# A change to a kernel

A Trainium2 kernel in Tile for eight cores. Each change is traced through the code before it is run; then its result is given, and at the end why.

## The inputs

From the reference program:

~~~python
kernel_name = 'mk_xattn_ffn_d1_seqx_r8_694b48'
~~~

The reference program's inputs, by name, type and shape, before any split over the cores:

~~~text
x: bfloat16 [8, 256, 128]
ctx_2048: bfloat16 [8, 512, 256]
L0_xattn_w_qkv: bfloat16 [384, 128]
L0_xattn_w_proj: bfloat16 [128, 128]
L0_xattn_b_proj: bfloat16 [128]
L0_ffn_conf_w: bfloat16 [8, 128]
L0_ffn_conf_b: bfloat16 [8]
L0_ffn_gate_w: bfloat16 [8, 512, 128]
L0_ffn_up_w: bfloat16 [8, 512, 128]
L0_ffn_down_w: bfloat16 [8, 128, 512]
L0_ffn_wealth: bfloat16 [8]
~~~

## The kernel

This version passes the check below.

~~~python
from concourse import bass, mybir
from concourse.masks import make_identity
F32 = mybir.dt.float32
BF = mybir.dt.bfloat16
ACT = mybir.ActivationFunctionType
ALU = mybir.AluOpType
AX = mybir.AxisListType
ENG = mybir.EngineType
SAFE = 60.0
GROUPS = [list(range(8))]
def input_shard_spec():
    d = ("core_a", "core_b", "hbm")
    return {
        "x": (d, None, None),
        "ctx_2048": (d, None, None),
        "L0_ffn_gate_w": (d, None, None),
        "L0_ffn_up_w": (d, None, None),
        "L0_ffn_down_w": (d, None, None),
    }
def kernel(tc, ins, outs):
    nc = tc.nc
    out = outs[0]
    x, ctx = ins["x"], ins["ctx_2048"]
    NI = 2
    with (
        tc.sbuf_pool(name="const", bufs=1) as cp,
        tc.sbuf_pool(name="work", bufs=3) as wp,
        tc.sbuf_pool(name="pexp", bufs=12) as pp,
        tc.psum_pool(name="psS", bufs=3) as psS,
        tc.psum_pool(name="psA", bufs=2) as psA,
    ):
        x_sb = cp.tile([128, 2, 128], BF, name="x_sb")
        wq_sb = cp.tile([128, 3, 128], BF, name="wq_sb")
        ctx_sb = cp.tile([128, 4, 256], BF, name="ctx_sb")
        nc.sync.dma_start(out=x_sb[:, 0, :], in_=x[0, 0:128, :])
        nc.sync.dma_start(out=wq_sb[:], in_=ins["L0_xattn_w_qkv"][:, :].rearrange("(t p) c -> p t c", p=128))
        nc.sync.dma_start(out=ctx_sb[:], in_=ctx[0].rearrange("(t p) c -> p t c", p=128))
        nc.sync.dma_start(out=x_sb[:, 1, :], in_=x[0, 128:256, :])
        gw_sb = cp.tile([128, 4, 128], BF, name="gw_sb")
        uw_sb = cp.tile([128, 4, 128], BF, name="uw_sb")
        dw_sb = cp.tile([128, 512], BF, name="dw_sb")
        nc.sync.dma_start(out=gw_sb[:], in_=ins["L0_ffn_gate_w"][0].rearrange("(t p) c -> p t c", p=128))
        nc.sync.dma_start(out=uw_sb[:], in_=ins["L0_ffn_up_w"][0].rearrange("(t p) c -> p t c", p=128))
        nc.sync.dma_start(out=dw_sb[:], in_=ins["L0_ffn_down_w"][0])
        wp_sb = cp.tile([128, 128], BF, name="wp_sb")
        nc.sync.dma_start(out=wp_sb[:], in_=ins["L0_xattn_w_proj"][:, :])
        cw_sb = cp.tile([8, 128], BF, name="cw_sb")
        nc.sync.dma_start(out=cw_sb[:], in_=ins["L0_ffn_conf_w"][:, :])
        bp_sb = cp.tile([128, 128], BF, name="bp_sb")
        nc.sync.dma_start(out=bp_sb[:], in_=ins["L0_xattn_b_proj"][:].partition_broadcast(128))
        cb_sb = cp.tile([128, 8], BF, name="cb_sb")
        nc.sync.dma_start(out=cb_sb[:], in_=ins["L0_ffn_conf_b"][:].partition_broadcast(128))
        we_sb = cp.tile([128, 8], BF, name="we_sb")
        nc.sync.dma_start(out=we_sb[:], in_=ins["L0_ffn_wealth"][:].partition_broadcast(128))
        with tc.manual_schedule(engines={ENG.PE, ENG.Activation, ENG.DVE, ENG.Pool}):
            ident = cp.tile([128, 128], BF, name="ident")
            maskf = cp.tile([128, 16, 128], BF, name="maskf")
            msk = cp.tile([128, 16], BF, name="msk")
            warm = cp.tile([128, 512], BF, name="warm")
            epst = cp.tile([128, 1], F32, name="epst")
            neghalf = cp.tile([128, 1], F32, name="neghalf")
            vx = cp.tile([128, 6, 16, 9], BF, name="vx")
            iota8 = cp.tile([128, 8], F32, name="iota8")
            nc.vector.memset(warm[:], 0.0)
            nc.vector.memset(epst[:], 1e-5)
            nc.gpsimd.memset(msk[:], 1.0)
            nc.gpsimd.affine_select(out=msk[:], in_=msk[:], pattern=[[-8, 16]], base=0, channel_multiplier=1, compare_op=ALU.is_ge, fill=0.0)
            nc.gpsimd.affine_select(out=msk[:], in_=msk[:], pattern=[[8, 16]], base=7, channel_multiplier=-1, compare_op=ALU.is_ge, fill=0.0)
            def mask_piece(i):
                nc.vector.tensor_copy(out=maskf[:, i * 4:i * 4 + 4, :], in_=msk[:, i * 4:i * 4 + 4].unsqueeze(2).to_broadcast([128, 4, 128]))
            make_identity(nc, ident[:])
            nc.gpsimd.memset(neghalf[:], -0.5)
            nc.gpsimd.memset(vx[:, :, :, 8:9], 1.0)
            nc.gpsimd.iota(iota8[:], pattern=[[1, 8]], base=0, channel_multiplier=0, allow_small_or_imprecise_dtypes=True)
            def ln_stats(src, tag, act=False, mid=()):
                mid = list(mid)
                st = wp.tile([128, 6], F32, name="st", tag="st" + tag)
                mv = wp.tile([128, 2], F32, name="mv", tag="mv" + tag)
                rs = wp.tile([128, 1], F32, name="rs", tag="rs" + tag)
                nc.vector.bn_stats(out=st[:], in_=src)
                if mid:
                    mid.pop(0)()
                nc.vector.bn_aggr(out=mv[:], in_=st[:])
                if act:
                    nc.scalar.activation(out=rs[:], in_=mv[:, 1:2], func=ACT.Sqrt, bias=epst[:])
                    if mid:
                        mid.pop(0)()
                    nc.vector.reciprocal(out=rs[:], in_=rs[:])
                else:
                    nc.vector.tensor_scalar(out=mv[:, 1:2], in0=mv[:, 1:2], scalar1=1e-5, scalar2=None, op0=ALU.add)
                    nc.gpsimd.tensor_tensor(out=rs[:], in0=mv[:, 1:2], in1=neghalf[:], op=ALU.pow)
                    if mid:
                        mid.pop(0)()
                return mv, rs
            def ln_apply(src, dst, mv, rs):
                nc.vector.tensor_scalar(out=dst, in0=src, scalar1=mv[:, 0:1], scalar2=rs[:], op0=ALU.subtract, op1=ALU.mult)
            xn = cp.tile([128, 2, 128], BF, name="xn")
            wqT = cp.tile([128, 3, 128], BF, name="wqT")
            kT = cp.tile([128, 768], BF, name="kT")
            xnT = cp.tile([128, 256], BF, name="xnT")
            qT = cp.tile([128, 256], BF, name="qT")
            qblk = cp.tile([128, 2, 16, 128], BF, name="qblk")
            def warm_up(n):
                ps = psS.tile([128, 2, 512], F32, name="wps", tag="s")
                for i in range(n):
                    nc.tensor.matmul(ps[:, 0, :], warm[:, 0:128], warm[:], start=True, stop=True)
            def xn_transpose(t):
                ps = psA.tile([128, 128], BF, name="pst", tag="a")
                nc.tensor.transpose(ps[:], xn[:, t, :], ident[:])
                nc.vector.tensor_copy(out=xnT[:, t * 128:(t + 1) * 128], in_=ps[:])
            def q_proj(t):
                qk = psA.tile([128, 128], F32, name="qk", tag="a")
                nc.tensor.matmul(qk[:], wqT[:, 0, :], xnT[:, t * 128:(t + 1) * 128], start=True, stop=True)
                nc.vector.tensor_copy(out=qT[:, t * 128:(t + 1) * 128], in_=qk[:])
            def q_block(t, hq, eng):
                eng.tensor_tensor(
                    out=qblk[:, t, hq * 4:hq * 4 + 4, :],
                    in0=qT[:, t * 128:(t + 1) * 128].unsqueeze(1).to_broadcast([128, 4, 128]),
                    in1=maskf[:, hq * 4:hq * 4 + 4, :], op=ALU.mult)
            NOP = lambda: None
            warm_up(6)
            mask_piece(0)
            mask_piece(1)
            mv0, rs0 = ln_stats(x_sb[:, 0, :], "a", True, mid=[NOP, lambda: mask_piece(2)])
            nc.scalar.preload_act_table_set("exp_and_others")
            ln_apply(x_sb[:, 0, :], xn[:, 0, :], mv0, rs0)
            ps = psS.tile([128, 3, 128], BF, name="pst", tag="s")
            for t in range(3):
                nc.tensor.transpose(ps[:, t, :], wq_sb[:, t, :], ident[:])
            nc.vector.tensor_copy(out=wqT[:, 0, :], in_=ps[:, 0, :])
            mask_piece(3)
            xn_transpose(0)
            mv1, rs1 = ln_stats(x_sb[:, 1, :], "a", False)
            psk = psS.tile([128, 4, 128], BF, name="pst", tag="s")
            for t in range(4):
                nc.tensor.transpose(psk[:, t, :], ctx_sb[:, t, 0:128], ident[:])
            nc.scalar.copy(out=kT[:, 0:512], in_=psk[:].rearrange("p a b -> p (a b)"))
            nc.scalar.copy(out=wqT[:, 1:3, :], in_=ps[:, 1:3, :])
            q_proj(0)
            nc.gpsimd.tensor_copy(out=vx[:, 0:4, :, 0:8], in_=ctx_sb[:, :, 128:256].rearrange("p t (h d) -> p t h d", d=8))
            SC = 8 ** -0.5
            x1 = cp.tile([128, 2, 128], F32, name="x1")
            x2 = cp.tile([128, 2, 128], BF, name="x2")
            x2T = cp.tile([128, 256], BF, name="x2T")
            comb = cp.tile([128, 2, 8], F32, name="comb")
            xb = cp.tile([128, 2, 128], F32, name="xb")
            ob = cp.tile([128, 2, 128], BF, name="ob")
            wT = cp.tile([128, 12, 128], BF, name="wT")
            wall = cp.tile([128, 8, 12, 128], BF, name="wall")
            wpT = cp.tile([128, 128], BF, name="wpT")
            cwT = cp.tile([128, 8], BF, name="cwT")
            def s_unit(t, j, mid=None, split=False):
                sp = psS.tile([128, 2, 512], F32, name="sp", tag="s")
                pe = pp.tile([128, 2, 4, 128], BF, name="pe", tag="pe")
                for b in range(2):
                    u = 2 * j + b
                    kt, hq = u // 4, u % 4
                    if mid:
                        mid(hq)
                    nc.tensor.matmul(sp[:, b, :], kT[:, kt * 128:(kt + 1) * 128],
                                     qblk[:, t, hq * 4:hq * 4 + 4, :].rearrange("p a b -> p (a b)"), start=True, stop=True)
                    if split:
                        nc.scalar.activation(out=pe[:, b].rearrange("p b c -> p (b c)"), in_=sp[:, b], func=ACT.Exp, scale=SC)
                if not split:
                    nc.scalar.activation(out=pe[:].rearrange("p a b c -> p a (b c)"), in_=sp[:], func=ACT.Exp, scale=SC)
                return pe
            def pv_unit(o, pe, j):
                for b in range(2):
                    u = 2 * j + b
                    kt, hq = u // 4, u % 4
                    for hh in range(4):
                        h = hq * 4 + hh
                        nc.tensor.matmul(o[:, h, :], pe[:, b, hh, :], vx[:, kt, h, :],
                                         start=(u == 0 and hh == 0), stop=(kt == 5), skip_group_check=True)
            def self_x():
                xn_transpose(1)
            def self_kq():
                qk = psA.tile([128, 2, 256], F32, name="qk", tag="a")
                nc.tensor.matmul(qk[:, 0, :], wqT[:, 1, :], xnT[:], start=True, stop=True)
                nc.tensor.matmul(qk[:, 1, 0:128], wqT[:, 0, :], xnT[:, 128:256], start=True, stop=True)
                nc.vector.tensor_copy(out=kT[:, 512:768], in_=qk[:, 0, :])
                nc.vector.tensor_copy(out=qT[:, 128:256], in_=qk[:, 1, 0:128])
            def self_v():
                vs = psA.tile([128, 2, 128], F32, name="vs", tag="a")
                for t in range(2):
                    nc.tensor.matmul(vs[:, t, :], xnT[:, t * 128:(t + 1) * 128], wqT[:, 2, :], start=True, stop=True)
                nc.vector.tensor_copy(out=vx[:, 4:6, :, 0:8], in_=vs[:].rearrange("p t (h d) -> p t h d", d=8))
            def wtrans(j):
                srcw = (gw_sb, uw_sb, dw_sb)[j]
                ps = psA.tile([128, 4, 128], BF, name="pst", tag="a")
                for t in range(4):
                    s = srcw[:, t, :] if j < 2 else srcw[:, t * 128:(t + 1) * 128]
                    nc.tensor.transpose(ps[:, t, :], s, ident[:])
                nc.vector.tensor_copy(out=wT[:, j * 4:j * 4 + 4, :], in_=ps[:])
            def wgather():
                with tc.collective(replica_groups=GROUPS, shared_outs=[wall[:]], sems=1) as cc:
                    cc.remote_dma_broadcast_einops(
                        wall[:].rearrange("p r a b -> p r (a b)"), wT[:].rearrange("p a b -> p (a b)"), remote_sem=cc.sems[0], repeat="R p f -> S p R f")
                    cc.wait_inc(cc.sems[0], 16, acquire=[wall[:]])
            def small_trans():
                ps = psA.tile([128, 2, 128], BF, name="pst", tag="a")
                nc.tensor.transpose(ps[:, 0, :], wp_sb[:], ident[:])
                nc.tensor.transpose(ps[:, 1, 0:8], cw_sb[:], ident[0:8, 0:8])
                nc.vector.tensor_copy(out=wpT[:], in_=ps[:, 0, :])
                nc.vector.tensor_copy(out=cwT[:], in_=ps[:, 1, 0:8])
                for t in range(2):
                    nc.gpsimd.tensor_tensor(out=xb[:, t, :], in0=x_sb[:, t, :], in1=bp_sb[:], op=ALU.add)
            def chain(t, o):
                S = {}
                def c0():
                    rd = wp.tile([128, 16], F32, name="rd")
                    nc.vector.reciprocal(out=rd[:], in_=o[:, :, 8])
                    a = wp.tile([128, 16, 8], BF, name="a")
                    nc.vector.tensor_tensor(out=a[:], in0=o[:, :, 0:8], in1=rd[:].unsqueeze(2).to_broadcast([128, 16, 8]), op=ALU.mult)
                    ps = psA.tile([128, 128], BF, name="pst", tag="a")
                    nc.tensor.transpose(ps[:], a[:].rearrange("p h d -> p (h d)"), ident[:])
                    S["aT"] = aT = wp.tile([128, 128], BF, name="aT")
                    nc.vector.tensor_copy(out=aT[:], in_=ps[:])
                def c1():
                    pj = psA.tile([128, 128], F32, name="pj", tag="a")
                    nc.tensor.matmul(pj[:], aT_fb[:, t * 128:(t + 1) * 128], wpT[:], start=True, stop=False)
                    nc.tensor.matmul(pj[:], S["aT"][:], wpT[:], start=False, stop=True)
                    nc.vector.tensor_tensor(out=x1[:, t, :], in0=pj[:], in1=xb[:, t, :], op=ALU.add)
                    mv, rs = ln_stats(x1[:, t, :], "b")
                    ln_apply(x1[:, t, :], x2[:, t, :], mv, rs)
                def c2():
                    ps = psA.tile([128, 128], BF, name="pst", tag="a")
                    nc.tensor.transpose(ps[:], x2[:, t, :], ident[:])
                    nc.vector.tensor_copy(out=x2T[:, t * 128:(t + 1) * 128], in_=ps[:])
                def c3():
                    lg = psA.tile([128, 8], F32, name="lg", tag="a")
                    nc.tensor.matmul(lg[:], x2T[:, t * 128:(t + 1) * 128], cwT[:], start=True, stop=True)
                    S["z"] = z = wp.tile([128, 8], F32, name="z")
                    nc.vector.tensor_tensor(out=z[:], in0=lg[:], in1=cb_sb[:], op=ALU.add)
                    nc.scalar.activation(out=z[:], in_=z[:], func=ACT.Tanh, scale=0.5)
                def c4():
                    z = S["z"]
                    nc.vector.tensor_scalar(out=z[:], in0=z[:], scalar1=0.5, scalar2=0.5, op0=ALU.mult, op1=ALU.add)
                    nc.vector.tensor_tensor(out=z[:], in0=z[:], in1=we_sb[:], op=ALU.mult)
                    m8 = wp.tile([128, 8], F32, name="m8")
                    i8 = wp.tile([128, 8], mybir.dt.uint32, name="i8")
                    nc.vector.max_with_indices(m8[:], i8[:], z[:])
                    S["idf"] = idf = wp.tile([128, 2], F32, name="idf")
                    nc.vector.tensor_copy(out=idf[:], in_=i8[:, 0:2])
                    S["dl"] = dl = wp.tile([128, 2], F32, name="dl")
                    nc.vector.tensor_tensor(out=dl[:, 0:1], in0=m8[:, 0:1], in1=m8[:, 1:2], op=ALU.subtract)
                    nc.vector.tensor_tensor(out=dl[:, 1:2], in0=m8[:, 1:2], in1=m8[:, 0:1], op=ALU.subtract)
                    nc.scalar.activation(out=dl[:], in_=dl[:], func=ACT.Tanh, scale=0.5)
                def c5():
                    dl, idf = S["dl"], S["idf"]
                    w12 = wp.tile([128, 2], F32, name="w12")
                    nc.vector.tensor_scalar(out=w12[:], in0=dl[:], scalar1=0.5, scalar2=0.5, op0=ALU.mult, op1=ALU.add)
                    c0_ = wp.tile([128, 8], F32, name="c0")
                    nc.vector.tensor_scalar(out=c0_[:], in0=iota8[:], scalar1=idf[:, 0:1], scalar2=w12[:, 0:1], op0=ALU.is_equal, op1=ALU.mult)
                    c1_ = wp.tile([128, 8], F32, name="c1")
                    nc.vector.tensor_scalar(out=c1_[:], in0=iota8[:], scalar1=idf[:, 1:2], scalar2=w12[:, 1:2], op0=ALU.is_equal, op1=ALU.mult)
                    nc.vector.tensor_tensor(out=comb[:, t, :], in0=c0_[:], in1=c1_[:], op=ALU.add)
                return [c0, c1, c2, c3, c4, c5]
            def f_gu(t, e):
                gu = psS.tile([128, 2, 4, 128], F32, name="gu", tag="s")
                for half in range(2):
                    for c in range(4):
                        nc.tensor.matmul(gu[:, half, c, :], wall[:, e, half * 4 + c, :], x2T[:, t * 128:(t + 1) * 128], start=True, stop=True)
                return gu
            def f_act(gu, tanh):
                sil = wp.tile([128, 4, 128], BF, name="sil")
                hh = wp.tile([128, 4, 128], BF, name="hh")
                if tanh:
                    nc.scalar.activation(out=sil[:], in_=gu[:, 0], func=ACT.Tanh, scale=0.5)
                    th = wp.tile([128, 4, 128], BF, name="th")
                    nc.vector.scalar_tensor_tensor(out=th[:], in0=sil[:], scalar=1.0, in1=gu[:, 0], op0=ALU.add, op1=ALU.mult)
                    nc.vector.scalar_tensor_tensor(out=hh[:], in0=gu[:, 1], scalar=0.5, in1=th[:], op0=ALU.mult, op1=ALU.mult)
                else:
                    nc.scalar.activation(out=sil[:], in_=gu[:, 0], func=ACT.Silu)
                    nc.vector.tensor_tensor(out=hh[:], in0=gu[:, 1], in1=sil[:], op=ALU.mult)
                return hh
            def f_down(t, e, hh):
                dn = psA.tile([128, 128], F32, name="dn", tag="a")
                for c in range(4):
                    nc.tensor.matmul(dn[:], hh[:, c, :], wall[:, e, 8 + c, :], start=(c == 0), stop=(c == 3))
                if e < 6:
                    sc = wp.tile([128, 128], F32, name="sc")
                    if e % 2 == 0 or e < NI:
                        nc.scalar.activation(out=sc[:], in_=dn[:], func=ACT.Copy, scale=comb[:, t, e:e + 1])
                    else:
                        nc.vector.tensor_scalar(out=sc[:], in0=dn[:], scalar1=comb[:, t, e:e + 1], scalar2=None, op0=ALU.mult)
                    nc.gpsimd.tensor_tensor(out=x1[:, t, :], in0=sc[:], in1=x1[:, t, :], op=ALU.add)
                else:
                    nc.vector.scalar_tensor_tensor(
                        out=(x1 if e < 7 else ob)[:, t, :], in0=dn[:], scalar=comb[:, t, e:e + 1], in1=x1[:, t, :], op0=ALU.mult, op1=ALU.add)
            every = cp.tile([128, 2, 8, 128], BF, name="every")
            def send(t):
                with tc.collective(replica_groups=GROUPS, shared_outs=[every[:, t]], sems=1) as cc:
                    cc.remote_dma_broadcast_einops(every[:, t], ob[:, t, :], remote_sem=cc.sems[0], repeat="R p f -> S p R f")
                    cc.wait_inc(cc.sems[0], 16, acquire=[every[:, t]])
                nc.sync.dma_start(out=out[:, t * 128:(t + 1) * 128, :].rearrange("b p c -> p b c"), in_=every[:, t])
            sq = cp.tile([128, 1024], BF, name="sq")
            nmax = cp.tile([16, 4], F32, name="nmax")
            okt = cp.tile([16, 2], BF, name="okt")
            flag = cp.tile([1, 1], mybir.dt.int32, name="flag")
            af = cp.tile([128, 2, 16, 8], BF, name="af")
            aT_fb = cp.tile([128, 256], BF, name="aT_fb")
            def sq_ctx():
                nc.vector.tensor_tensor(out=sq[:, 0:512], in0=kT[:, 0:512], in1=kT[:, 0:512], op=ALU.mult)
            def sq_self():
                nc.gpsimd.memset(okt[:, 1:2], 1.0)
                nc.gpsimd.memset(aT_fb[:], 0.0)
                nc.vector.tensor_tensor(out=sq[:, 512:768], in0=kT[:, 512:768], in1=kT[:, 512:768], op=ALU.mult)
                nc.vector.tensor_tensor(out=sq[:, 768:1024], in0=qT[:], in1=qT[:], op=ALU.mult)
            def norm_ctx():
                pn = psA.tile([16, 512], F32, name="pn", tag="a")
                nc.tensor.matmul(pn[:], msk[:], sq[:, 0:512], start=True, stop=True)
                nc.vector.tensor_reduce(out=nmax[:, 0:1], in_=pn[:], axis=AX.X, op=ALU.max)
            def norm_self():
                pn = psA.tile([16, 2, 256], F32, name="pn", tag="a")
                nc.tensor.matmul(pn[:].rearrange("p a b -> p (a b)"), msk[:], sq[:, 512:1024], start=True, stop=True)
                nc.vector.tensor_reduce(out=nmax[:, 1:3], in_=pn[:], axis=AX.X, op=ALU.max)
                nc.vector.tensor_tensor(out=nmax[:, 3:4], in0=nmax[:, 0:1], in1=nmax[:, 1:2], op=ALU.max)
                nc.vector.tensor_tensor(out=nmax[:, 3:4], in0=nmax[:, 3:4], in1=nmax[:, 2:3], op=ALU.mult)
                nc.vector.tensor_scalar(out=okt[:, 0:1], in0=nmax[:, 3:4], scalar1=8.0 * SAFE * SAFE, scalar2=None, op0=ALU.is_le)
            def norm_flag():
                pf = psA.tile([1, 1], F32, name="pf", tag="a")
                nc.tensor.matmul(pf[:], okt[:, 0:1], okt[:, 1:2], start=True, stop=True)
                nc.vector.tensor_scalar(out=flag[:], in0=pf[:], scalar1=15.5, scalar2=None, op0=ALU.is_lt)
            def true_max_attention(done):
                with tc.For_i(0, 16) as h:
                    for t in range(2):
                        sp = psS.tile([128, 2, 512], F32, name="sp", tag="s")
                        sf = sp[:].rearrange("p a b -> p (a b)")
                        ql = qblk[:, t, bass.ds(h, 1), :].rearrange("p a b -> p (a b)")
                        nc.tensor.matmul(sf[:, 0:512], ql, kT[:, 0:512], start=True, stop=True)
                        nc.tensor.matmul(sf[:, 512:768], ql, kT[:, 512:768], start=True, stop=True)
                        nm = wp.tile([128, 1], F32, name="nm")
                        nc.vector.tensor_reduce(out=nm[:], in_=sf[:, 0:768], axis=AX.X, op=ALU.max)
                        nc.vector.tensor_scalar(out=nm[:], in0=nm[:], scalar1=-SC, scalar2=None, op0=ALU.mult)
                        pq = wp.tile([128, 768], BF, name="pq")
                        nc.scalar.activation(out=pq[:], in_=sf[:, 0:768], func=ACT.Exp, scale=SC, bias=nm[:])
                        pt = psS.tile([128, 6, 128], BF, name="pt", tag="s")
                        for kt in range(6):
                            nc.tensor.transpose(pt[:, kt, :], pq[:, kt * 128:(kt + 1) * 128], ident[:])
                        pT = wp.tile([128, 6, 128], BF, name="pT")
                        nc.vector.tensor_copy(out=pT[:], in_=pt[:])
                        of = psS.tile([128, 9], F32, name="of", tag="s")
                        for kt in range(6):
                            nc.tensor.matmul(of[:], pT[:, kt, :], vx[:, kt, bass.ds(h, 1), :].rearrange("p a b -> p (a b)"), start=(kt == 0), stop=(kt == 5))
                        rf = wp.tile([128, 1], F32, name="rf")
                        nc.vector.reciprocal(out=rf[:], in_=of[:, 8:9])
                        nc.vector.tensor_scalar(out=af[:, t, bass.ds(h, 1), :].rearrange("p a b -> p (a b)"), in0=of[:, 0:8], scalar1=rf[:], scalar2=None, op0=ALU.mult)
                for t in range(2):
                    pt = psS.tile([128, 128], BF, name="pt", tag="s")
                    nc.tensor.transpose(pt[:], af[:, t].rearrange("p h d -> p (h d)"), ident[:])
                    nc.vector.tensor_copy(out=aT_fb[:, t * 128:(t + 1) * 128], in_=pt[:])
                nc.vector.memset(kT[:], 0.0)
                nc.vector.memset(qblk[:], 0.0)
                nc.vector.memset(vx[:, :, :, 0:8], 0.0)
                for pe in done:
                    nc.vector.memset(pe[:], 1.0)
            pes = {}
            def pv_some(o, t, n):
                for _ in range(n):
                    if (t, nxt[0]) in pes and nxt[0] < 12:
                        pv_unit(o, pes.pop((t, nxt[0])), nxt[0])
                        nxt[0] += 1
            def do_if():
                fv = nc.values_load(flag[0:1, 0:1], min_val=0, max_val=1, skip_runtime_bounds_check_because="only whether it is zero is used")
                with tc.If(fv, preferred_fallthrough_block=False):
                    true_max_attention([pes[k] for k in sorted(pes)])
            nxt = [0]
            qb = lambda hq: q_block(0, hq, nc.vector)
            def qb_first(hq):
                qb(hq)
                if hq == 1:
                    ln_apply(x_sb[:, 1, :], xn[:, 1, :], mv1, rs1)
            pes[0, 0] = s_unit(0, 0, mid=qb_first, split=True)
            pes[0, 1] = s_unit(0, 1, mid=qb)
            sq_ctx()
            self_x()
            pes[0, 2] = s_unit(0, 2)
            self_kq()
            norm_ctx()
            pes[0, 3] = s_unit(0, 3)
            sq_self()
            norm_self()
            pes[0, 4] = s_unit(0, 4)
            wtrans(0)
            norm_flag()
            pes[0, 5] = s_unit(0, 5)
            wtrans(1)
            self_v()
            pes[0, 6] = s_unit(0, 6)
            wtrans(2)
            small_trans()
            do_if()
            wgather()
            o0 = psA.tile([128, 16, 9], F32, name="o", tag="a")
            for hq in range(4):
                q_block(1, hq, nc.vector)
            for j in range(7, 12):
                pes[0, j] = s_unit(0, j)
                pv_some(o0, 0, 2 if j > 7 else 1)
            ch = chain(0, o0)
            gq = {}
            pes[1, 0] = s_unit(1, 0)
            pv_some(o0, 0, 2)
            pes[1, 1] = s_unit(1, 1)
            pv_some(o0, 0, 2)
            nxt = [0]
            o1 = None
            for j in range(2, 12):
                pes[1, j] = s_unit(1, j)
                if j == 2:
                    ch[0]()
                    o1 = psA.tile([128, 16, 9], F32, name="o", tag="a")
                if 3 <= j < 8:
                    ch[j - 2]()
                pv_some(o1, 1, 2 if j in (3, 5) else 1)
                if j in (6, 8) and NI:
                    e = (j - 6) // 2
                    gq[e] = f_act(f_gu(0, e), True)
                if j in (8, 10) and NI:
                    e = (j - 8) // 2
                    f_down(0, e, gq[e])
            ch1 = chain(1, o1)
            units = [(0, e) for e in range(NI, 8)] + [(1, e) for e in range(8)]
            n = len(units)
            gus, hhs = {}, {}
            pv_some(o1, 1, 1)
            gus[0] = f_gu(*units[0])
            pv_some(o1, 1, 1)
            ch1[0]()
            gus[1] = f_gu(*units[1])
            gus[2] = f_gu(*units[2])
            ch1[1]()
            for k in range(n):
                hhs[k] = f_act(gus.pop(k), False)
                if k == 1:
                    ch1[2]()
                if k == 2:
                    ch1[3]()
                if k == 3:
                    ch1[4]()
                if k == 4:
                    ch1[5]()
                t, e = units[k]
                f_down(t, e, hhs.pop(k))
                if e == 7:
                    send(t)
                if k + 3 < n:
                    gus[k + 3] = f_gu(*units[k + 3])
~~~

## The check

Each version is built for the chip and then run in the instruction-level simulator with its race detector on. The run must end, and the outputs must be finite and agree with the reference within bounds. A version can fail by a data race, a semaphore race, a deadlock, NaN or inf, wrong values, a read of memory that it has not written, or a refusal by the build. The simulator fills memory that was never written with NaN and refuses most reads of bytes that still belong to an earlier tile. Tile gives a tile its slot at its first write; tiles of one tag take their slots in the order in which the code first writes them, while other ready work may be reordered; a deadlock over slots is found when the kernel is built.

## Change 1, to the kernel above

~~~diff
--- before.py
+++ after.py
@@ -21,11 +21,11 @@
     nc = tc.nc
     out = outs[0]
     x, ctx = ins["x"], ins["ctx_2048"]
-    NI = 2
+    NI = 3
     with (
         tc.sbuf_pool(name="const", bufs=1) as cp,
         tc.sbuf_pool(name="work", bufs=3) as wp,
-        tc.sbuf_pool(name="pexp", bufs=12) as pp,
+        tc.sbuf_pool(name="pexp", bufs=9) as pp,
         tc.psum_pool(name="psS", bufs=3) as psS,
         tc.psum_pool(name="psA", bufs=2) as psA,
     ):
@@ -149,21 +149,24 @@
             wall = cp.tile([128, 8, 12, 128], BF, name="wall")
             wpT = cp.tile([128, 128], BF, name="wpT")
             cwT = cp.tile([128, 8], BF, name="cwT")
-            def s_unit(t, j, mid=None, split=False):
-                sp = psS.tile([128, 2, 512], F32, name="sp", tag="s")
-                pe = pp.tile([128, 2, 4, 128], BF, name="pe", tag="pe")
+            sps, pes = {}, {}
+            def s_mm(g, mid=None):
+                t, j = divmod(g, 12)
+                sps[g] = sp = psS.tile([128, 2, 512], F32, name="sp", tag="s")
                 for b in range(2):
-                    u = 2 * j + b
-                    kt, hq = u // 4, u % 4
+                    kt, hq = divmod(2 * j + b, 4)
                     if mid:
                         mid(hq)
                     nc.tensor.matmul(sp[:, b, :], kT[:, kt * 128:(kt + 1) * 128],
                                      qblk[:, t, hq * 4:hq * 4 + 4, :].rearrange("p a b -> p (a b)"), start=True, stop=True)
-                    if split:
+            def s_exp(g, split=False):
+                sp = sps.pop(g)
+                pes[g] = pe = pp.tile([128, 2, 4, 128], BF, name="pe", tag="pe")
+                if split:
+                    for b in range(2):
                         nc.scalar.activation(out=pe[:, b].rearrange("p b c -> p (b c)"), in_=sp[:, b], func=ACT.Exp, scale=SC)
-                if not split:
+                else:
                     nc.scalar.activation(out=pe[:].rearrange("p a b c -> p a (b c)"), in_=sp[:], func=ACT.Exp, scale=SC)
-                return pe
             def pv_unit(o, pe, j):
                 for b in range(2):
                     u = 2 * j + b
@@ -207,47 +210,59 @@
                     nc.gpsimd.tensor_tensor(out=xb[:, t, :], in0=x_sb[:, t, :], in1=bp_sb[:], op=ALU.add)
             def chain(t, o):
                 S = {}
-                def c0():
+                def d0():
                     rd = wp.tile([128, 16], F32, name="rd")
                     nc.vector.reciprocal(out=rd[:], in_=o[:, :, 8])
-                    a = wp.tile([128, 16, 8], BF, name="a")
+                    S["a"] = a = wp.tile([128, 16, 8], BF, name="a")
                     nc.vector.tensor_tensor(out=a[:], in0=o[:, :, 0:8], in1=rd[:].unsqueeze(2).to_broadcast([128, 16, 8]), op=ALU.mult)
+                def p1():
                     ps = psA.tile([128, 128], BF, name="pst", tag="a")
-                    nc.tensor.transpose(ps[:], a[:].rearrange("p h d -> p (h d)"), ident[:])
+                    nc.tensor.transpose(ps[:], S["a"][:].rearrange("p h d -> p (h d)"), ident[:])
                     S["aT"] = aT = wp.tile([128, 128], BF, name="aT")
                     nc.vector.tensor_copy(out=aT[:], in_=ps[:])
-                def c1():
+                def p2a():
                     pj = psA.tile([128, 128], F32, name="pj", tag="a")
                     nc.tensor.matmul(pj[:], aT_fb[:, t * 128:(t + 1) * 128], wpT[:], start=True, stop=False)
                     nc.tensor.matmul(pj[:], S["aT"][:], wpT[:], start=False, stop=True)
                     nc.vector.tensor_tensor(out=x1[:, t, :], in0=pj[:], in1=xb[:, t, :], op=ALU.add)
-                    mv, rs = ln_stats(x1[:, t, :], "b")
-                    ln_apply(x1[:, t, :], x2[:, t, :], mv, rs)
-                def c2():
+                    S["st"] = st = wp.tile([128, 6], F32, name="st", tag="stb")
+                    nc.vector.bn_stats(out=st[:], in_=x1[:, t, :])
+                def p2b():
+                    S["mv"] = mv = wp.tile([128, 2], F32, name="mv", tag="mvb")
+                    S["rs"] = rs = wp.tile([128, 1], F32, name="rs", tag="rsb")
+                    nc.vector.bn_aggr(out=mv[:], in_=S["st"][:])
+                    nc.vector.tensor_scalar(out=mv[:, 1:2], in0=mv[:, 1:2], scalar1=1e-5, scalar2=None, op0=ALU.add)
+                    nc.gpsimd.tensor_tensor(out=rs[:], in0=mv[:, 1:2], in1=neghalf[:], op=ALU.pow)
+                def p2c():
+                    ln_apply(x1[:, t, :], x2[:, t, :], S["mv"], S["rs"])
+                def p3():
                     ps = psA.tile([128, 128], BF, name="pst", tag="a")
                     nc.tensor.transpose(ps[:], x2[:, t, :], ident[:])
                     nc.vector.tensor_copy(out=x2T[:, t * 128:(t + 1) * 128], in_=ps[:])
-                def c3():
+                def p4():
                     lg = psA.tile([128, 8], F32, name="lg", tag="a")
                     nc.tensor.matmul(lg[:], x2T[:, t * 128:(t + 1) * 128], cwT[:], start=True, stop=True)
                     S["z"] = z = wp.tile([128, 8], F32, name="z")
                     nc.vector.tensor_tensor(out=z[:], in0=lg[:], in1=cb_sb[:], op=ALU.add)
+                def p5():
+                    z = S["z"]
                     nc.scalar.activation(out=z[:], in_=z[:], func=ACT.Tanh, scale=0.5)
-                def c4():
-                    z = S["z"]
                     nc.vector.tensor_scalar(out=z[:], in0=z[:], scalar1=0.5, scalar2=0.5, op0=ALU.mult, op1=ALU.add)
                     nc.vector.tensor_tensor(out=z[:], in0=z[:], in1=we_sb[:], op=ALU.mult)
+                def p6():
+                    z = S["z"]
                     m8 = wp.tile([128, 8], F32, name="m8")
                     i8 = wp.tile([128, 8], mybir.dt.uint32, name="i8")
-                    nc.vector.max_with_indices(m8[:], i8[:], z[:])
-                    S["idf"] = idf = wp.tile([128, 2], F32, name="idf")
-                    nc.vector.tensor_copy(out=idf[:], in_=i8[:, 0:2])
+                    nc.vector.max(out=m8[:], in_=z[:])
                     S["dl"] = dl = wp.tile([128, 2], F32, name="dl")
                     nc.vector.tensor_tensor(out=dl[:, 0:1], in0=m8[:, 0:1], in1=m8[:, 1:2], op=ALU.subtract)
                     nc.vector.tensor_tensor(out=dl[:, 1:2], in0=m8[:, 1:2], in1=m8[:, 0:1], op=ALU.subtract)
+                    nc.vector.max_index(i8[:], m8[:], z[:])
+                    S["idf"] = idf = wp.tile([128, 2], F32, name="idf")
+                    nc.vector.tensor_copy(out=idf[:], in_=i8[:, 0:2])
+                def p7():
+                    dl, idf = S["dl"], S["idf"]
                     nc.scalar.activation(out=dl[:], in_=dl[:], func=ACT.Tanh, scale=0.5)
-                def c5():
-                    dl, idf = S["dl"], S["idf"]
                     w12 = wp.tile([128, 2], F32, name="w12")
                     nc.vector.tensor_scalar(out=w12[:], in0=dl[:], scalar1=0.5, scalar2=0.5, op0=ALU.mult, op1=ALU.add)
                     c0_ = wp.tile([128, 8], F32, name="c0")
@@ -255,32 +270,42 @@
                     c1_ = wp.tile([128, 8], F32, name="c1")
                     nc.vector.tensor_scalar(out=c1_[:], in0=iota8[:], scalar1=idf[:, 1:2], scalar2=w12[:, 1:2], op0=ALU.is_equal, op1=ALU.mult)
                     nc.vector.tensor_tensor(out=comb[:, t, :], in0=c0_[:], in1=c1_[:], op=ALU.add)
-                return [c0, c1, c2, c3, c4, c5]
+                return dict(d0=d0, p1=p1, p2a=p2a, p2b=p2b, p2c=p2c, p3=p3, p4=p4, p5=p5, p6=p6, p7=p7)
             def f_gu(t, e):
                 gu = psS.tile([128, 2, 4, 128], F32, name="gu", tag="s")
                 for half in range(2):
                     for c in range(4):
                         nc.tensor.matmul(gu[:, half, c, :], wall[:, e, half * 4 + c, :], x2T[:, t * 128:(t + 1) * 128], start=True, stop=True)
                 return gu
-            def f_act(gu, tanh):
-                sil = wp.tile([128, 4, 128], BF, name="sil")
-                hh = wp.tile([128, 4, 128], BF, name="hh")
+            F = {}
+            def f_gu_(u):
+                F[u] = {"gu": f_gu(*u)}
+            def f_silu(u, tanh=False):
+                F[u]["sil"] = sil = wp.tile([128, 4, 128], BF, name="sil")
                 if tanh:
-                    nc.scalar.activation(out=sil[:], in_=gu[:, 0], func=ACT.Tanh, scale=0.5)
+                    nc.scalar.activation(out=sil[:], in_=F[u]["gu"][:, 0], func=ACT.Tanh, scale=0.5)
+                else:
+                    nc.scalar.activation(out=sil[:], in_=F[u]["gu"][:, 0], func=ACT.Silu)
+            def f_mul(u, tanh=False):
+                gu, sil = F[u]["gu"], F[u]["sil"]
+                F[u]["hh"] = hh = wp.tile([128, 4, 128], BF, name="hh")
+                if tanh:
                     th = wp.tile([128, 4, 128], BF, name="th")
                     nc.vector.scalar_tensor_tensor(out=th[:], in0=sil[:], scalar=1.0, in1=gu[:, 0], op0=ALU.add, op1=ALU.mult)
                     nc.vector.scalar_tensor_tensor(out=hh[:], in0=gu[:, 1], scalar=0.5, in1=th[:], op0=ALU.mult, op1=ALU.mult)
                 else:
-                    nc.scalar.activation(out=sil[:], in_=gu[:, 0], func=ACT.Silu)
                     nc.vector.tensor_tensor(out=hh[:], in0=gu[:, 1], in1=sil[:], op=ALU.mult)
-                return hh
-            def f_down(t, e, hh):
-                dn = psA.tile([128, 128], F32, name="dn", tag="a")
+            def f_down(u):
+                t, e = u
+                F[u]["dn"] = dn = psA.tile([128, 128], F32, name="dn", tag="a")
                 for c in range(4):
-                    nc.tensor.matmul(dn[:], hh[:, c, :], wall[:, e, 8 + c, :], start=(c == 0), stop=(c == 3))
+                    nc.tensor.matmul(dn[:], F[u]["hh"][:, c, :], wall[:, e, 8 + c, :], start=(c == 0), stop=(c == 3))
+            def f_acc(u):
+                t, e = u
+                dn = F.pop(u)["dn"]
                 if e < 6:
                     sc = wp.tile([128, 128], F32, name="sc")
-                    if e % 2 == 0 or e < NI:
+                    if e % 2 == 0 and e >= NI:
                         nc.scalar.activation(out=sc[:], in_=dn[:], func=ACT.Copy, scale=comb[:, t, e:e + 1])
                     else:
                         nc.vector.tensor_scalar(out=sc[:], in0=dn[:], scalar1=comb[:, t, e:e + 1], scalar2=None, op0=ALU.mult)
@@ -322,128 +347,132 @@
                 pf = psA.tile([1, 1], F32, name="pf", tag="a")
                 nc.tensor.matmul(pf[:], okt[:, 0:1], okt[:, 1:2], start=True, stop=True)
                 nc.vector.tensor_scalar(out=flag[:], in0=pf[:], scalar1=15.5, scalar2=None, op0=ALU.is_lt)
-            def true_max_attention(done):
+            def true_max_attention():
                 with tc.For_i(0, 16) as h:
                     for t in range(2):
-                        sp = psS.tile([128, 2, 512], F32, name="sp", tag="s")
-                        sf = sp[:].rearrange("p a b -> p (a b)")
                         ql = qblk[:, t, bass.ds(h, 1), :].rearrange("p a b -> p (a b)")
-                        nc.tensor.matmul(sf[:, 0:512], ql, kT[:, 0:512], start=True, stop=True)
-                        nc.tensor.matmul(sf[:, 512:768], ql, kT[:, 512:768], start=True, stop=True)
-                        nm = wp.tile([128, 1], F32, name="nm")
-                        nc.vector.tensor_reduce(out=nm[:], in_=sf[:, 0:768], axis=AX.X, op=ALU.max)
-                        nc.vector.tensor_scalar(out=nm[:], in0=nm[:], scalar1=-SC, scalar2=None, op0=ALU.mult)
+                        sa = psA.tile([128, 512], F32, name="sa", tag="a")
+                        nc.tensor.matmul(sa[:], ql, kT[:, 0:512], start=True, stop=True)
+                        sb = psA.tile([128, 256], F32, name="sb", tag="a")
+                        nc.tensor.matmul(sb[:], ql, kT[:, 512:768], start=True, stop=True)
+                        nm = wp.tile([128, 2], F32, name="nm")
+                        nc.vector.tensor_reduce(out=nm[:, 0:1], in_=sa[:], axis=AX.X, op=ALU.max)
+                        nc.vector.tensor_reduce(out=nm[:, 1:2], in_=sb[:], axis=AX.X, op=ALU.max)
+                        nc.vector.tensor_tensor(out=nm[:, 0:1], in0=nm[:, 0:1], in1=nm[:, 1:2], op=ALU.max)
+                        nc.vector.tensor_scalar(out=nm[:, 0:1], in0=nm[:, 0:1], scalar1=-SC, scalar2=None, op0=ALU.mult)
                         pq = wp.tile([128, 768], BF, name="pq")
-                        nc.scalar.activation(out=pq[:], in_=sf[:, 0:768], func=ACT.Exp, scale=SC, bias=nm[:])
-                        pt = psS.tile([128, 6, 128], BF, name="pt", tag="s")
+                        nc.scalar.activation(out=pq[:, 0:512], in_=sa[:], func=ACT.Exp, scale=SC, bias=nm[:, 0:1])
+                        nc.scalar.activation(out=pq[:, 512:768], in_=sb[:], func=ACT.Exp, scale=SC, bias=nm[:, 0:1])
+                        pt = psA.tile([128, 6, 128], BF, name="pt", tag="a")
                         for kt in range(6):
                             nc.tensor.transpose(pt[:, kt, :], pq[:, kt * 128:(kt + 1) * 128], ident[:])
                         pT = wp.tile([128, 6, 128], BF, name="pT")
                         nc.vector.tensor_copy(out=pT[:], in_=pt[:])
-                        of = psS.tile([128, 9], F32, name="of", tag="s")
+                        of = psA.tile([128, 9], F32, name="of", tag="a")
                         for kt in range(6):
                             nc.tensor.matmul(of[:], pT[:, kt, :], vx[:, kt, bass.ds(h, 1), :].rearrange("p a b -> p (a b)"), start=(kt == 0), stop=(kt == 5))
                         rf = wp.tile([128, 1], F32, name="rf")
                         nc.vector.reciprocal(out=rf[:], in_=of[:, 8:9])
                         nc.vector.tensor_scalar(out=af[:, t, bass.ds(h, 1), :].rearrange("p a b -> p (a b)"), in0=of[:, 0:8], scalar1=rf[:], scalar2=None, op0=ALU.mult)
                 for t in range(2):
-                    pt = psS.tile([128, 128], BF, name="pt", tag="s")
+                    pt = psA.tile([128, 128], BF, name="pt", tag="a")
                     nc.tensor.transpose(pt[:], af[:, t].rearrange("p h d -> p (h d)"), ident[:])
                     nc.vector.tensor_copy(out=aT_fb[:, t * 128:(t + 1) * 128], in_=pt[:])
                 nc.vector.memset(kT[:], 0.0)
                 nc.vector.memset(qblk[:], 0.0)
                 nc.vector.memset(vx[:, :, :, 0:8], 0.0)
-                for pe in done:
+                for pe in pes.values():
                     nc.vector.memset(pe[:], 1.0)
-            pes = {}
-            def pv_some(o, t, n):
-                for _ in range(n):
-                    if (t, nxt[0]) in pes and nxt[0] < 12:
-                        pv_unit(o, pes.pop((t, nxt[0])), nxt[0])
-                        nxt[0] += 1
-            def do_if():
-                fv = nc.values_load(flag[0:1, 0:1], min_val=0, max_val=1, skip_runtime_bounds_check_because="only whether it is zero is used")
-                with tc.If(fv, preferred_fallthrough_block=False):
-                    true_max_attention([pes[k] for k in sorted(pes)])
-            nxt = [0]
+                for sp in sps.values():
+                    nc.vector.memset(sp[:], 0.0)
             qb = lambda hq: q_block(0, hq, nc.vector)
             def qb_first(hq):
                 qb(hq)
                 if hq == 1:
                     ln_apply(x_sb[:, 1, :], xn[:, 1, :], mv1, rs1)
-            pes[0, 0] = s_unit(0, 0, mid=qb_first, split=True)
-            pes[0, 1] = s_unit(0, 1, mid=qb)
+            def qb_one(hq):
+                q_block(1, hq, nc.vector)
+            def do_if():
+                fv = nc.values_load(flag[0:1, 0:1], min_val=0, max_val=1, skip_runtime_bounds_check_because="only whether it is zero is used")
+                with tc.If(fv, preferred_fallthrough_block=False):
+                    true_max_attention()
+            O = {}
+            def pv(g):
+                t, j = divmod(g, 12)
+                if j == 0:
+                    O[t] = psA.tile([128, 16, 9], F32, name="o", tag="a")
+                pv_unit(O[t], pes.pop(g), j)
+            C = {}
+            def ch(t, n):
+                def f():
+                    if t not in C:
+                        C[t] = chain(t, O[t])
+                    C[t][n]()
+                return f
+            def fn(f, *a):
+                return lambda: f(*a)
+            u0, u1, u2, u3 = (0, 0), (0, 1), (0, 2), (0, 3)
+            items = {
+                0: [self_kq, norm_ctx],
+                1: [sq_self, norm_self],
+                2: [fn(wtrans, 0), fn(qb_one, 0), norm_flag],
+                3: [fn(wtrans, 1), fn(qb_one, 1)],
+                4: [self_v, fn(wtrans, 2), fn(qb_one, 2), fn(qb_one, 3)],
+                5: [small_trans, do_if, wgather],
+                6: [fn(pv, 0)],
+                7: [fn(pv, 1), fn(pv, 2)],
+                8: [fn(pv, 3), fn(pv, 4)],
+                9: [fn(pv, 5), fn(pv, 6)],
+                10: [fn(pv, 7), fn(pv, 8)],
+                11: [fn(pv, 9), fn(pv, 10)],
+                12: [fn(pv, 11), ch(0, "d0")],
+                13: [ch(0, "p1"), fn(pv, 12)],
+                14: [ch(0, "p2a"), ch(0, "p2b"), fn(pv, 13)],
+                15: [ch(0, "p2c"), fn(pv, 14)],
+                16: [ch(0, "p3"), fn(pv, 15)],
+                17: [ch(0, "p4"), fn(f_gu_, u0), fn(pv, 16)],
+                18: [ch(0, "p5"), ch(0, "p6"), fn(f_silu, u0, True), fn(f_mul, u0, True), fn(pv, 17)],
+                19: [ch(0, "p7"), fn(f_gu_, u1), fn(f_down, u0), fn(f_acc, u0), fn(pv, 18)],
+                20: [fn(f_silu, u1, True), fn(f_mul, u1, True), fn(pv, 19)],
+                21: [fn(f_gu_, u2), fn(f_down, u1), fn(f_acc, u1), fn(pv, 20)],
+                22: [fn(f_silu, u2, True), fn(f_mul, u2, True), fn(pv, 21)],
+                23: [fn(f_gu_, u3), fn(pv, 22), fn(f_down, u2), fn(f_acc, u2)],
+            }
+            s_mm(0, qb_first)
+            s_mm(1, qb)
             sq_ctx()
-            self_x()
-            pes[0, 2] = s_unit(0, 2)
-            self_kq()
-            norm_ctx()
-            pes[0, 3] = s_unit(0, 3)
-            sq_self()
-            norm_self()
-            pes[0, 4] = s_unit(0, 4)
-            wtrans(0)
-            norm_flag()
-            pes[0, 5] = s_unit(0, 5)
-            wtrans(1)
-            self_v()
-            pes[0, 6] = s_unit(0, 6)
-            wtrans(2)
-            small_trans()
-            do_if()
-            wgather()
-            o0 = psA.tile([128, 16, 9], F32, name="o", tag="a")
-            for hq in range(4):
-                q_block(1, hq, nc.vector)
-            for j in range(7, 12):
-                pes[0, j] = s_unit(0, j)
-                pv_some(o0, 0, 2 if j > 7 else 1)
-            ch = chain(0, o0)
-            gq = {}
-            pes[1, 0] = s_unit(1, 0)
-            pv_some(o0, 0, 2)
-            pes[1, 1] = s_unit(1, 1)
-            pv_some(o0, 0, 2)
-            nxt = [0]
-            o1 = None
-            for j in range(2, 12):
-                pes[1, j] = s_unit(1, j)
-                if j == 2:
-                    ch[0]()
-                    o1 = psA.tile([128, 16, 9], F32, name="o", tag="a")
-                if 3 <= j < 8:
-                    ch[j - 2]()
-                pv_some(o1, 1, 2 if j in (3, 5) else 1)
-                if j in (6, 8) and NI:
-                    e = (j - 6) // 2
-                    gq[e] = f_act(f_gu(0, e), True)
-                if j in (8, 10) and NI:
-                    e = (j - 8) // 2
-                    f_down(0, e, gq[e])
-            ch1 = chain(1, o1)
+            xn_transpose(1)
+            s_mm(2)
+            for g in range(24):
+                s_exp(g, split=(g == 0))
+                if 3 <= g + 2 < 24 and g >= 1:
+                    s_mm(g + 2)
+                for f in items[g]:
+                    f()
+            pv(23)
             units = [(0, e) for e in range(NI, 8)] + [(1, e) for e in range(8)]
             n = len(units)
-            gus, hhs = {}, {}
-            pv_some(o1, 1, 1)
-            gus[0] = f_gu(*units[0])
-            pv_some(o1, 1, 1)
-            ch1[0]()
-            gus[1] = f_gu(*units[1])
-            gus[2] = f_gu(*units[2])
-            ch1[1]()
-            for k in range(n):
-                hhs[k] = f_act(gus.pop(k), False)
-                if k == 1:
-                    ch1[2]()
-                if k == 2:
-                    ch1[3]()
-                if k == 3:
-                    ch1[4]()
-                if k == 4:
-                    ch1[5]()
-                t, e = units[k]
-                f_down(t, e, hhs.pop(k))
-                if e == 7:
-                    send(t)
-                if k + 3 < n:
-                    gus[k + 3] = f_gu(*units[k + 3])
+            f_gu_(units[1])
+            ch(1, "d0")()
+            f_gu_(units[2])
+            ch(1, "p1")()
+            post = {0: ["p2a"], 1: ["p2b", "p2c"], 2: ["p3"], 3: ["p4"], 4: ["p5", "p6"], 5: ["p7"]}
+            for k in range(n + 1):
+                if k < n:
+                    f_silu(units[k])
+                if k in post and post[k][0] in ("p2a",):
+                    for c in post[k]:
+                        ch(1, c)()
+                if k < n:
+                    f_mul(units[k])
+                if k >= 1:
+                    f_down(units[k - 1])
+                if k in post and post[k][0] not in ("p2a",):
+                    for c in post[k]:
+                        ch(1, c)()
+                if k >= 1:
+                    f_acc(units[k - 1])
+                    if units[k - 1][1] == 7:
+                        send(units[k - 1][0])
+                    if k + 2 < n:
+                        f_gu_(units[k + 2])
~~~

### Trace

1. The diff in order.
 - `NI` 2→3. Pool `pexp` 12→9 slots.
 - `s_unit` is split into `s_mm` (psS tag "s", stored in `sps`) and `s_exp` (tag "pe", stored in `pes`).
 - `chain` is cut into d0 to p7. `max_with_indices` becomes `max` plus `max_index`. `mv`, `rs` and `st` are inlined with tags "mvb", "rsb", "stb".
 - `f_act` and `f_down` are cut into `f_silu`, `f_mul`, `f_down`, `f_acc` with a dict `F`. The ACT/DVE choice in `f_acc` changes.
 - `true_max_attention` moves from psS to psA tiles and also memsets the live `sps`.
 - The driver becomes a 24-step loop over `items` plus a rearranged tail. `q_block(1, ...)` moves before `do_if`.

2. PSUM total. psS holds 3 slots of [128,2,512] fp32, 4 KiB or 2 banks each, so 6 banks. psA holds 2 slots of at most 2 KiB. `sa` is 2048 B, `sb` 1024 B, the bf16 `pt` 1536 B and `of` 36 B, so psA keeps one bank per slot. 6 + 2 = 8 banks, the full PSUM.

3. Do psS tiles ever need a fourth slot? Before the loop, `wps`, `ps` and `psk` are followed by S0, S1, S2. Each earlier tile has its last use (`nc.scalar.copy` for `ps` and `psk`) above them in program order. At g=0 nothing is issued, since `3 <= g + 2` fails and S2 already exists. At g=1, S1 is popped and S3 comes; S2 and S3 are live. At g=17, exp(17) frees one, S18 and S19 are live, and gu u0 is the third. At g=18, exp(18) precedes S20: S19, u0 and S20 make three. u0 then ends at `f_mul`. At g=19: S20, S21, u1. At g=20: S21, S22, u1. At g=21: S22, S23, u2. At g=23 only u3 is live. The tail adds units[1] and units[2], making three. At k=1 `f_mul` of units[1] precedes units[3]. No fourth slot is requested.

4. Does psA deadlock around `o`? O[0] is allocated at g=6, after `small_trans`, and is last read by `d0` at g=12. Nothing else takes psA from g=6 to g=12. At g=13 `p1` takes one slot for `ps` and then pv(12) allocates O[1]; `d0` has already closed O[0]. From g=13 to g=23 one slot rotates. p2a's `pj` ends with the x1 add, p3's `ps` with a copy, and p4's `lg` with the z add. `dn` of u0 is written and accumulated inside g=19, that of u1 in g=21 and that of u2 in g=23. In the tail `d0` of t=1 ends O[1]. At k=2, `f_down(units[1])` takes one slot and `p3` the other, with `f_acc` after. That is exactly two, and `p3`'s copy does not depend on `f_acc`. k=3 with `lg` has the same shape. Every wait points backward in program order.

5. Do nine `pe` slots suffice? exp(6) makes pes 0 to 6 live, seven tiles, and pv(0) removes one. exp(7) makes seven again and pv(1), pv(2) leave five. exp(8) makes six and leaves four. At g=9 five become three, at g=10 four become two, at g=11 three become one (unit 11). At g=12, exp(12) makes two and pv(11) leaves one. Steady state is at most two. The peak is seven of nine.

6. Are score operands ready? S0 and S1 call `mid` with hq 0,1 then 2,3, so all four t=0 blocks exist before S2. kT columns 512:768 first serve kt=4, which is j=8, issued at g=6; `self_kq` writes them in items[0]. That also writes qT[128:256], and qblk for t=1 is built in items 2, 3 and 4. Its first score is S12, issued at g=10. `xn_transpose(1)` follows the `ln_apply` in `qb_first(1)`. vx tiles 4 and 5 come from `self_v` at g=4, ahead of pv(8).

7. The guard: `sq_ctx` precedes `norm_ctx` (g=0), `sq_self` and `norm_self` are at g=1, `norm_flag` at g=2, `do_if` at g=5. Each input is written earlier.

8. If the branch is taken, do units already in flight spoil the result? At g=5 pes holds 0 to 5 and sps holds 6 and 7. The loops set the first to 1.0 and the second to 0.0, so exp gives 1. Later scores use zeroed kT and qblk and also give 1. vx data is zero while column 8 stays 1.0, so the denominator is 768 and `a` is zero; `aT_fb` supplies the answer. qblk t=1 is now written before the branch reads it and is not rewritten afterwards. The fp32 DVE memset of PSUM is legal: the Trainium skill's page on PSUM allows VectorE writes of 4-byte types. In the loop sa and sb fill both slots, `pq` reads both, and only then are `pt` and `of` written. No circle forms.

9. Chain operands. `d0` stores `S["a"]` for `p1`. `p2a` makes `st`, `p2b` makes `mv` and `rs`, `p2c` uses them. `p4` makes z, `p5` updates it, `p6` computes m8, `dl`, then i8 and `idf`, and `p7` reads `dl` and `idf`. `max_index(i8, m8, z)` receives m8 from the `max` above it, uint32 output and fp32 input. The printed lines do not show the builder's signature; the argument order matches output, maxima, values. Two-pass index search is a pair the skill's PSUM page names, `MATCH_VALUE_LOAD` with `FIND_INDEX_8`, on the Vector engine.

10. FFN coverage. Pre-units are (0,0), (0,1), (0,2); `units` starts at (0,NI)=(0,3), which is u3, already given a gu at g=23. n=13. units[5]=(1,0) gets its gu at k=3, after `p3` at k=2 wrote x2T for t=1. Its `f_acc` runs at k=6, after `p7` at k=5 wrote comb. x1 for t=1 comes from `p2a` at k=0. For t=0, `p7` precedes `f_acc(u0)` within g=19. At k=13 the last unit (1,7) is downed, accumulated and sent; the k+2<13 test stops gu at units[12], issued at k=10. All 16 units occur once.

11. Does `f_acc` drop an expert? Experts 0 to 5 take `sc` by ACT only for e=4, else by DVE, then Pool adds SBUF operands only. e=6 writes x1 and e=7 writes ob. The `sil` and `hh` tiles overlap at most two deep under bufs=3. `wall` is first read at g=17, after `wgather` at g=5 with its acquire.

12. Forecast: no slot, ordering or coverage fault follows from the printed lines. The riskiest new accesses are scores held in `sps` across the branch and across `f_gu`. They are closed by `for sp in sps.values()` with its memset and by the three-slot count of step 3. Some doubt stays on the split `max`/`max_index` call.

Verdict before the run: it passes the check (chance of passing: 84 in 100).

### Result

The version passed the check.

## Why change 1 passed

A near version deadlocked:

~~~text
concourse.bass_interp.DeadlockException: Deadlock detected!
Tile sp_343 (needed by I-331, BassTileLoopBlock from kernel.py::351) is waiting for a slot of tag 's' of pool 'psS' (bufs=3); only 2 of that tag's slots are held (by sp_296, sp_313), but this control-flow block can't start until as many are free as its body uses.
If the tiles on a line above must be live at the same time, raise bufs= for their tag or give some of them another tag.
Core 0 deadlocked waiting for tile slot sp_343 (space=PSUM, bytes=524288, tag=Some("s_psS_104")) in instruction I-331
[cut]
~~~

From that version to this one:

~~~diff
--- before.py
+++ after.py
@@ -351,14 +351,17 @@
                 with tc.For_i(0, 16) as h:
                     for t in range(2):
-                        sp = psS.tile([128, 2, 512], F32, name="sp", tag="s")
-                        sf = sp[:].rearrange("p a b -> p (a b)")
                         ql = qblk[:, t, bass.ds(h, 1), :].rearrange("p a b -> p (a b)")
-                        nc.tensor.matmul(sf[:, 0:512], ql, kT[:, 0:512], start=True, stop=True)
-                        nc.tensor.matmul(sf[:, 512:768], ql, kT[:, 512:768], start=True, stop=True)
-                        nm = wp.tile([128, 1], F32, name="nm")
-                        nc.vector.tensor_reduce(out=nm[:], in_=sf[:, 0:768], axis=AX.X, op=ALU.max)
-                        nc.vector.tensor_scalar(out=nm[:], in0=nm[:], scalar1=-SC, scalar2=None, op0=ALU.mult)
+                        sa = psA.tile([128, 512], F32, name="sa", tag="a")
+                        nc.tensor.matmul(sa[:], ql, kT[:, 0:512], start=True, stop=True)
+                        sb = psA.tile([128, 256], F32, name="sb", tag="a")
+                        nc.tensor.matmul(sb[:], ql, kT[:, 512:768], start=True, stop=True)
+                        nm = wp.tile([128, 2], F32, name="nm")
+                        nc.vector.tensor_reduce(out=nm[:, 0:1], in_=sa[:], axis=AX.X, op=ALU.max)
+                        nc.vector.tensor_reduce(out=nm[:, 1:2], in_=sb[:], axis=AX.X, op=ALU.max)
+                        nc.vector.tensor_tensor(out=nm[:, 0:1], in0=nm[:, 0:1], in1=nm[:, 1:2], op=ALU.max)
+                        nc.vector.tensor_scalar(out=nm[:, 0:1], in0=nm[:, 0:1], scalar1=-SC, scalar2=None, op0=ALU.mult)
                         pq = wp.tile([128, 768], BF, name="pq")
-                        nc.scalar.activation(out=pq[:], in_=sf[:, 0:768], func=ACT.Exp, scale=SC, bias=nm[:])
+                        nc.scalar.activation(out=pq[:, 0:512], in_=sa[:], func=ACT.Exp, scale=SC, bias=nm[:, 0:1])
+                        nc.scalar.activation(out=pq[:, 512:768], in_=sb[:], func=ACT.Exp, scale=SC, bias=nm[:, 0:1])
                         pt = psA.tile([128, 6, 128], BF, name="pt", tag="a")
                         for kt in range(6):
~~~

The break to avoid was at the fallback loop's entry. At g=5 `s_exp(5)` and `s_mm(7)` run before `do_if`, so score tiles 6 and 7 are still in `sps`; their exps come after the If, so two of the three psS slots stay held through it. In the near version the loop body still allocated `sp = psS.tile(...)` once for each of two t values. The message names the rule: the block "can't start until as many are free as its body uses", with "only 2 of that tag's slots are held (by sp_296, sp_313)". These two are units 6 and 7, the only score tiles in `sps` at the If. One slot is left free, and the body, with an `sp` tile for each t, needs more than one.

Here `sa = psA.tile([128, 512], F32, name="sa", tag="a")` and `sb` replace `sp`, so the printed body takes nothing from psS. Both psA slots can be freed first: `small_trans` finishes with its tile before `do_if`, and `O[0]` is first written in `items[6]`. In the kernel before the change, `s_unit` issued each unit's exp together with its matmuls, on one side of the If, so no psS tile waited across it.

If the branch runs, `for sp in sps.values()` zeroes the held scores. Whether the check took the branch is not shown; treat it as not run.

On a chip. No chip run of this version is shown, and a pass in the simulator leaves that open.

The trace in hindsight. The forecast was right, but the deciding question was only half met. Step 8 noted that units 6 and 7 sit in `sps` at the branch and that sa and sb fill both psA slots; step 4 put `O[0]` after `small_trans`. No step asked whether the loop block could enter while two psS slots are held. Step 12 credits "the three-slot count of step 3", a count that omits the branch; what keeps entry possible is the move to psA. The pass settles the `max`/`max_index` call form left open in steps 9 and 12, a guess about an unprinted signature, as far as the build and simulator go.

To carry over. When a change keeps tiles live across a Tile If or loop, compare the slots of each tag held at its entry with the slots its body takes, since the block needs them free before it starts.
